# A change to a kernel

A Trainium2 kernel in raw Bass. Each change is traced through the code before it is run; then its result is given, and at the end why.

## The inputs

From the reference program:

~~~python
kernel_name = 'mk_adaln_d1_jaxref_r8_c929d4'
~~~

The reference program's inputs, by name, type and shape:

~~~text
L0_attn_x: float32 [16, 256, 128]
L0_attn_ln1_w: float32 [128]
L0_attn_Wq: float32 [128, 128]
L0_attn_Wk: float32 [128, 128]
L0_attn_Wv: float32 [128, 128]
L0_attn_rel_bias: float32 [32, 16]
L0_attn_scale: float32 [16]
L0_attn_Wo: float32 [128, 128]
L0_attn_ln2_w: float32 [128]
L0_attn_W1: float32 [128, 512]
L0_attn_W2: float32 [512, 128]
L0_ffn_gate_w: float32 [32, 128]
L0_ffn_w1: float32 [32, 128, 96]
L0_ffn_w3: float32 [32, 128, 96]
L0_ffn_w2: float32 [32, 96, 128]
L0_ffn_e_bias: float32 [32]
L0_c: float32 [16, 128]
L0_wmod: float32 [128, 768]
~~~

## The kernel

This version passes the check below. Parts that the changes do not touch are left out, as marked.

~~~python
from contextlib import ExitStack
import math
import numpy as np
import concourse.bass as bass
from concourse import mybir
ALU = mybir.AluOpType
ACT = mybir.ActivationFunctionType
F32 = mybir.dt.float32
BF16 = mybir.dt.bfloat16
I32 = mybir.dt.int32
U32 = mybir.dt.uint32
AX_X = mybir.AxisListType.X
RMAX = bass.bass_isa.ReduceOp.max
P = 128
NB, SEQ, D = 16, 256, 128
TPB = SEQ // P
NT = NB * TPB
# ... lines 18 to 20 left out
NE, TOPK, INNER = 32, 4, 96
# ... lines 22 to 26 left out
HW = SEQ + P
UW = 2 * HW
QH = 4
DW = 144
YROWS = NT * P * TOPK
PARTS = 2
FIRST_PART = 12
NV = PARTS * NE
REGION = max(FIRST_PART, NB - FIRST_PART) * SEQ + P
DUMMY = NV * REGION
XTILES = NT * TOPK + NV
XG = 4
# ... lines 39 to 46 stand in the diff
def bucket_one_hot():
# ... lines 48 to 57 left out
def build(nc, x, ln1_w, Wq, Wk, Wv, rel_bias, scale, Wo, ln2_w, W1, W2, gate_w, w1, w3, w2, e_bias, c, wmod,
          onehot, out):
    ctx = ExitStack()
    with ctx:
        def sb(name, shape, dt=F32):
            return ctx.enter_context(nc.sbuf_tensor(name, shape, dt))
        def sem(name):
            return ctx.enter_context(nc.semaphore(name))
        def dram(name, shape):
            return nc.dram_tensor(name, shape, F32, kind="Internal").ap()
        mod_rows = dram("mod_rows", (NB, 6 * D))
        dist_row = dram("dist_row", (H, RL))
# ... lines 70 to 75 stand in the diff
        rest = sb("rest", [P, P], BF16)
# ... lines 77 to 83 stand in the diff
        w2s = sb("w2s", [P, HID // P, D])
# ... lines 85 to 93 left out
        scT = sb("scT", [P, NB])
# ... lines 95 to 104 stand in the diff
        BIAS = sb("BIAS", [P, UNITS, UW])
# ... lines 106 to 110 left out
        var = sb("var", [P, NT])
        rstd = sb("rstd", [P, NT])
# ... lines 113 to 119 stand in the diff
        QKN = sb("QKN", [P, 2 * TPB * P])
# ... lines 121 to 125 left out
        QKT = YQ[:, NT * D:]
# ... lines 127 to 130 left out
        NARG = 2 * TPB * H + TPB
        arg = sb("arg", [P, NARG])
        rs = sb("rs", [P, NARG])
        nt1 = sb("nt1", [P, NARG])
# ... lines 135 to 141 stand in the diff
        yss = sb("yss", [P, NT])
        YN = sb("YN", [P, TPB, D])
        YNT = sb("YNT", [P, SEQ])
# ... lines 145 to 147 left out
        zt = XH
        hid_flat = [hid[i][:, :, :].rearrange("p c t -> p (c t)") for i in range(2)]
        mrow = hid_flat[1][0:NB, 0:6 * D].rearrange("b (m d) -> b m d", m=6)
# ... lines 151 to 159 stand in the diff
        score = sb("score", [P, TPB, NE])
        sel = sb("sel", [P, TPB, NE])
        top = sb("top", [P, TPB, 8])
        topi = sb("topi", [P, TPB, 8], U32)
        OH = [sb(f"OH{i}", [P, TPB, TOPK, NE], BF16) for i in range(2)]
        OHT = sb("OHT", [P, TPB, TOPK, NE])
# ... lines 166 to 196 stand in the diff
        xg = [PR[i][:, 0:XG * DW].rearrange("p (j w) -> p j w", w=DW) for i in range(4)]
# ... lines 198 to 203 left out
        G = [f[:, i * TPB * TOPK * D:(i + 1) * TPB * TOPK * D].rearrange("p (t k d) -> p t k d", t=TPB, k=TOPK)
# ... lines 205 to 209 left out
        PS = ctx.enter_context(nc.psum_tensor("PS", [P, 8, 512], F32))
        names = """ld_c ld_wm ident_ready ld_x0 ld_x ld_w ld_v ld_b ld_e pool_c pool_s pool_n
# ... lines 212 to 216 left out
            qkt_act qkt_dve qk_done l_ready g_max g_in g_dve exp_done pv_done yt_ready o2_done o3_done o4_done
# ... lines 218 to 227 stand in the diff
            return isinstance(b, int) and b in batches
        def bank(b, n=512, m=0):
            return PS[:, b, m:m + n]
        def pair_of(b, n):
# ... lines 232 to 244 stand in the diff
            eng.sem_inc(s["settled"], 1)
        class Steps:
            def __init__(self, eng, name, start=0, alone=False):
                self.eng, self.sem, self.n, self.at, self.alone = eng, s[name], start, 0, alone
# ... lines 249 to 252 left out
            def wait(self):
                self.eng.wait_ge(self.sem, self.at + self.n)
                if self.alone:
                    settle(self.eng)
# ... lines 257 to 273 left out
        def mean_var(dve, step, r, mean=mean, var=var, tmp=rstd, st1=st1, st2=st2):
# ... lines 275 to 283 left out
        def load_many(engine, table, at, top, n=8):
# ... lines 285 to 296 left out
        def _(sp):
# ... lines 298 to 343 left out
            sp.wait_ge(s["zero_ready"], 1)
# ... lines 345 to 353 stand in the diff
            sp.dma_start(w13v[:, :, 1, :], w3.rearrange("e d i -> d e i")).then_inc(s["ld_e"], 16)
            sp.wait_ge(s["zero_done"], 32)
            sp.wait_ge(s["pad_ready"], 1)
            def zero_behind(first):
                for row in load_many(mybir.EngineType.SP, pads, first, DUMMY):
# ... lines 359 to 365 stand in the diff
            def load_pair(rows, buf):
                for j in range(2 * XG):
# ... lines 368 to 375 stand in the diff
            def load_four(i):
                for pair in range(2):
                    rows = rows_at(i + 2 * pair + 4)
# ... lines 379 to 394 stand in the diff
            for b in range(NB):
                r = b % len(G)
                if b in (0, FIRST_PART):
                    slots = (FIRST_PART if b == 0 else NB) * TPB * TOPK
                    for g in range(SLOTS // 16):
                        sp.wait_ge(s[f"yst{g}"], 16 * 16 * (slots // SLOTS + (1 if g < slots % SLOTS // 16 else 0)))
                if b >= len(G):
                    sp.wait_ge(s[f"g_free{r}"], 1)
                sp.dma_start(G[r].rearrange("p t k d -> p (t k d)"), ysv[b]).then_inc(s[f"g_rows{r}"], 16)
        @block.gpsimd
        def _(pool):
# ... lines 406 to 417 left out
            pool.affine_select(out=rest[:, :], in_=rest[:, :], compare_op=ALU.is_ge, fill=0.0, base=0,
                               pattern=[[-1, P]], channel_multiplier=1)
            pool.memset(onesb[:, :], 1.0)
# ... lines 421 to 430 stand in the diff
            pool.memset(yidx[:, :].bitcast(F32), 0.0)
# ... lines 432 to 435 left out
            pool.memset(pad_row[:, :], 0.0).then_inc(s["zero_ready"], 1)
# ... lines 437 to 443 left out
            def scale_h(b, par):
                pool.wait_ge(s["xh_ready"], b + 1)
                settle(pool)
                pool.tensor_tensor(HB[par][:, :, :], XH[:, :, :], moda[:, bass.ds(b, 1), 1, :].to_broadcast([P, TPB, D]),
                                   ALU.mult).then_inc(s["h_scaled"], 1)
            def shift_h(b, par):
                pool.wait_ge(s["h_scaled"], b + 1)
                settle(pool)
                pool.tensor_tensor(HB[par][:, :, :], HB[par][:, :, :],
                                   moda[:, bass.ds(b, 1), 0, :].to_broadcast([P, TPB, D]), ALU.add).then_inc(s["h_ready"], 1)
# ... lines 454 to 571 left out
# ... lines 572 to 579 stand in the diff
                    for t in range(TPB):
                        for k in range(TOPK):
                            pool.indirect_dma_start(
# ... lines 583 to 596 stand in the diff
                            n = (half * groups + q) * YGROUP + j
# ... lines 598 to 606 stand in the diff
# ... lines 607 to 621 left out
            def raw(b, par):
                act.wait_ge(s["qkv_done"], b + 1)
                act.activation(RAW[par][:, :, :], PS[:, PRE:PRE + TPB, 0:3 * D], ACT.Copy).then_inc(s["raw_done"], 1)
# ... lines 625 to 694 left out
            def m_evac(b, n):
                act.wait_ge(s["m_t"], b + 1)
                act.activation(mT[n % 2], bank(0, SEQ), ACT.Copy).then_inc(s["m_tev"], 1)
# ... lines 698 to 708 left out
            def modulated(b, n, at_=4):
# ... lines 710 to 732 stand in the diff
                        for b, n in products:
                            y_squares(b, dust[n % 2])
                    elif not places:
                        for row in rows:
                            normal(*row, k)
                    relu(*batch)
                if places or not products:
                    for batch in rows:
                        normal(*batch, k)
# ... lines 742 to 763 stand in the diff
# ... lines 764 to 770 left out
            def a_T(i, par):
                act.wait_ge(s["at_pe"], i + 1)
                act.wait_ge(s["y_pe"], i + 1)
                act.activation(aT[par][0:INNER, :], PS[0:INNER, 2 + 2 * par, :], ACT.Copy).then_inc(s["at_act"], 1)
            act.sem_inc(s["at_act"], 2)
            def rows_ev(i, par):
                act.wait_ge(s["xt_pe"], i + 1)
                act.activation(xgT[par], bank(par), ACT.Copy).then_inc(s["xg_ev"], 1)
            def clear(n):
                if n < SLOTS // XG * LIVES:
# ... lines 781 to 787 stand in the diff
                    act.activation(yidx[:, m:m + XG].bitcast(F32), zero[:, :].to_broadcast([P, XG]), ACT.Copy
# ... lines 789 to 791 left out
            def step(i):
                if i + 1 < XSTEPS:
                    silu(i + 1, (i + 1) % 2)
                if i + 2 < XSTEPS:
                    rows_ev(i + 2, i % 2)
                a_T(i, i % 2)
                clear(i + 2)
# ... lines 799 to 807 left out
            for b in range(NB):
                act.wait_ge(s["acc_ready"], b + 1)
# ... lines 810 to 813 left out
        def _(pe):
# ... lines 815 to 861 left out
            def pair(b, par, j):
                if j == 0:
                    pe.wait_ge(s["qkt_act"], b + 1)
                if j == 2:
                    pe.wait_ge(s["qkt_dve"], b + 1)
                pe.wait_ge(s["l_ready"], b * UNITS + 2 * j + 2)
                for quad in range(QH):
                    r = slice(quad * QH * HD, (quad + 1) * QH * HD)
                    pe.matmul(bank(S_A + quad, SEQ), KT[par][r, 0:P], QM[par][r, j, :], start=True, stop=True)
                for quad in range(QH):
                    r = slice(quad * QH * HD, (quad + 1) * QH * HD)
                    last = pe.matmul(bank(S_A + quad, P, SEQ), KT[par][r, P:SEQ], QM[par][r, j, P:SEQ],
                                     start=True, stop=True)
                    if quad == 1:
                        last.then_inc(s["qk_done"], 1)
                last.then_inc(s["qk_done"], 1)
            def products(b, par, g, h_done=None):
# ... lines 879 to 1008 left out
            def ranks(b, n):
# ... lines 1010 to 1015 left out
# ... lines 1016 to 1022 stand in the diff
                    ranks(*places[0])
                if products:
                    hidden(*products[0])
                    m_transposes(*products[1])
                    mlp_out(*products[0])
                if products:
                    hidden(*products[1])
                    mlp_out(*products[1])
                for i, (b, n) in enumerate(rows):
                    row_transposes(b, n, b - 1, ROW_BANKS[i])
                if places:
                    ranks(*places[1])
                for i, batch in enumerate(rows):
                    scores(*batch, ROW_BANKS[i])
# ... lines 1037 to 1058 left out
            ranks(1, 1)
# ... lines 1060 to 1076 stand in the diff
            def rows_T(i, buf, turn):
                pe.wait_ge(s[f"x_rows{buf}"], 16 * XG * (turn + 1))
# ... lines 1079 to 1096 left out
            def down(i, par, experts):
                pe.wait_ge(s["at_act"], i + 1 + 2)
                pe.wait_ge(s["y_ev"], i * XG + XG)
# ... lines 1100 to 1107 left out
            def eight_steps(i, turn, now=None, ahead=None, left=XSTEPS):
                first = now is not None
                if first:
                    behind = []
                else:
                    ahead = experts(i + 1, 1)
                    behind = experts(i - 1, 1)
                    now = experts(i, 1)
                for n in range(8):
                    m, par = i + n, n % 2
                    if left >= n + 1:
                        gate_up(m + 1, 1 - par, ahead)
                    if left >= n + 2:
                        rows_T(m + 2, (n + 2) % 4, turn + (n + 2) // 4)
                    a_T(m, par)
                    if not first or n > 0:
                        down(m - 1, 1 - par, behind)
                    behind, now = now, ahead
                    if left >= n + 2 and n < 7:
                        ahead = experts(m + 2, 1)
            begin, ahead = experts(0, 1), experts(1, 1)
            rows_T(0, 0, 0)
# ... lines 1130 to 1136 stand in the diff
            pe.wait_ge(s["xg_ev"], XSTEPS)
            pe.wait_ge(s["y_ev"], XG * (XSTEPS + 2))
            n = 0
            for b in range(NB):
                if summed_on_pe(b):
                    r = b % len(G)
                    pe.wait_ge(s[f"g_rows{r}"], 16 * (b // len(G) + 1))
                    if n >= 4:
                        pe.wait_ge(s["acc_s"], n - 4 + 1)
                    for k in range(TOPK):
                        last = pe.matmul(bank(n % 4, SEQ), ident[:, :], G[r][:, :, k, :], start=(k == 0), stop=(k == TOPK - 1))
                    last.then_inc(s["ks_pe"], 1)
                    if b + len(G) < NB:
                        pe.wait_ge(s["ks_pe"], n + 1)
                        pe.sem_inc(s[f"g_free{r}"], 1)
                    n += 1
        @block.vector
        def _(dve):
            st = Steps(dve, "dve_s")
# ... lines 1156 to 1208 left out
            def plus_bias(b, u):
                dve.wait_ge(s["qk_done"], b * UNITS + u + 1)
                dve.wait_ge(s["exp_done"], b * UNITS + u + 1)
                at = S_A if u % 2 == 0 else S_B
# ... lines 1213 to 1358 left out
                sequence(b + 1, 0)
# ... lines 1360 to 1367 stand in the diff
                step = Steps(dve, "m_s")
                step.at = b * STEPS_M
                dve.wait_ge(s["m_z"], b + 1)
                for t in range(TPB):
                    c_ = b * TPB + t
                    root = rstd[:, c_:c_ + 1] if b < GROUP else rstd_g[:, 2 * TPB + j * TPB + t:2 * TPB + j * TPB + t + 1]
                    last = dve.scalar_tensor_tensor(zt[:, t, :], bank(3 + 4 * (n % 2), P, t * P), root,
# ... lines 1375 to 1381 stand in the diff
                step.wait()
# ... lines 1383 to 1386 left out
            def group_stats(g, first, n, nxt=()):
# ... lines 1388 to 1393 left out
                if nxt:
                    c_ = nxt[0][0] * TPB
                    dve.wait_ge(s["ys_ready"], nxt[1][0] + 1)
# ... lines 1397 to 1404 left out
            ids = nt1[:, 0:TPB * TOPK]
            oht = OHT[:, :, :, :].rearrange("p t k e -> p (t k) e")
            def pick(b, j):
# ... lines 1408 to 1436 left out
                step(dve.tensor_reduce(wsum[:, :], rk[:, :].rearrange("p (t k) -> p t k", t=TPB), AX_X, ALU.add))
# ... lines 1438 to 1444 stand in the diff
            def place(b, j):
# ... lines 1446 to 1448 left out
                step(dve.tensor_tensor(OHT[:, :, :, :], OH[j % 2][:, :, :, :],
                                       bank(6, TPB * NE, part_of(b) * TPB * NE).rearrange("p (t e) -> p t e", t=TPB).unsqueeze(2)
                                       .to_broadcast([P, TPB, TOPK, NE]), ALU.mult))
# ... lines 1452 to 1464 stand in the diff
                        place(*places[0])
                    if rows:
                        mlp_out(*rows[i], i)
                if rows:
                    group_stats(k, 0, 2 * TPB, pairs[k] if k < NPAIR else ())
# ... lines 1470 to 1475 stand in the diff
            pick(0, 0)
# ... lines 1477 to 1482 left out
            mlp_out(3, 3, 1)
# ... lines 1484 to 1547 stand in the diff
                if not first:
                    dve.wait_ge(s["y_ev"], i * XG - XG)
# ... lines 1550 to 1557 left out
            def y_evac(i, par, buf):
# ... lines 1559 to 1561 left out
                for k in range(XG):
                    dve.wait_ge(s["y_ev"], i * XG + (2 * XG + k))
# ... lines 1564 to 1566 left out
                    at_ = yidx[:, bass.ds(slots[k], 1)]
                    dve.tensor_tensor(at_, at_, tag[buf][:, k, 1:2], ALU.add).then_inc(s["y_ev"], 1)
            def step(i, n, left=XSTEPS):
                if left >= 1:
                    act_mul(i + 1, (n + 1) % 2)
                if left >= 2:
                    rows_ev(i + 2, (n + 2) % 4, first=at(i, 0, 1))
                if not at(i, 0):
                    y_evac(i - 1, (n + 1) % 2, (n + 3) % 4)
            for i in range(2):
                rows_ev(i, i, first=True)
# ... lines 1578 to 1584 stand in the diff
                i = XSTEPS - 4 + n
# ... lines 1586 to 1588 left out
            for b in range(NB):
                r, o = b % len(G), acc[b % 4]
# ... lines 1591 to 1597 stand in the diff
                    g = G[r]
                    dve.wait_ge(s[f"g_rows{r}"], 16 * (b // len(G) + 1))
                    dve.tensor_tensor(g[:, :, 0:2, :], g[:, :, 0:2, :], g[:, :, 2:4, :], ALU.add).then_inc(s["sum_s"], 1)
                    dve.wait_ge(s["sum_s"], 3 * m + 1)
                    dve.tensor_tensor(o, g[:, :, 0, :], g[:, :, 1, :], ALU.add).then_inc(s["sum_s"], 1)
# ... lines 1603 to 1609 stand in the diff
# ... lines 1610 to 1629 left out
~~~

## The check

Each version is built for the chip and then run in the instruction-level simulator with its race detector on. The run must end, and the outputs must be finite and agree with the reference within bounds. A version can fail by a data race, a semaphore race, a deadlock, NaN or inf, wrong values, a read of memory that it has not written, or a refusal by the build. The simulator fills memory that was never written with NaN and refuses most reads of bytes that still belong to an earlier tile. The race detector takes semaphore waits and drains, with what follows from them, as order. Queue order serves between TensorE's matmuls and transposes, except in the row-tile case below; on another engine it does not order a compute instruction's write after an earlier compute instruction's read, whatever the distance. It also counts as data races, when nothing orders them, two engines on one PSUM bank and 32-partition quadrant, reads included; two matmuls from different row tiles of one tiling mode into one bank and quadrant; and two Pool instructions in which different Q7 cores both read or both write the same 16 partitions, the cores being counted from each operand's start partition. A wait on an engine's compute instruction covers its earlier compute instructions. Most reads of SBUF or PSUM bytes last written under another tensor's name are refused, padding included.

## Change 1, to the kernel above

~~~diff
--- before.py
+++ after.py
@@ -39,8 +39,11 @@
 SLOTS = 64
 LIVES = YROWS // (SLOTS * P)
 YGROUP = 4
+PGROUPS = FIRST_PART * TPB * TOPK // YGROUP
 XSTEPS = XTILES // XG
 GROUP = 4
+BUFS = 8
+PTILES = [FIRST_PART * TPB * TOPK + NE, (NB - FIRST_PART) * TPB * TOPK + NE]
 NPAIR = NB // 2
 S_A, S_B = 0, 2
 PRE, CTX = 4, 6
@@ -70,6 +73,7 @@
         dist_rep = dram("dist_rep", (H, P, RL))
         xs = dram("xs", (DUMMY + P, DW))
         ys = dram("ys", (YROWS, D))
+        table = nc.dram_tensor("table", (PARTS, 4, P), I32, kind="Internal").ap()
         ident = sb("ident", [P, P])
         identb = sb("identb", [P, P], BF16)
         tri = sb("tri", [P, P], BF16)
@@ -77,7 +81,7 @@
         onesb = sb("onesb", [P, P], BF16)
         ones = sb("ones", [P, 1])
         iota_v = sb("iota_v", [P, NV])
-        tile_no = sb("tile_no", [P, 2])
+        tile_no = sb("tile_no", [P, 1])
         wqkv = sb("wqkv", [P, 3 * D])
         wo = sb("wo", [P, D])
         w1s = sb("w1s", [P, HID])
@@ -95,10 +99,11 @@
         relb = sb("relb", [NBUCKET, H])
         flagf = sb("flagf", [P, 4])
         flagi = sb("flagi", [1, 4], I32)
-        modb = sb("modb", [P, NB, 4, D])
-        mod_flat = modb[:, :, :, :].rearrange("p b m d -> p (b m d)")
-        moda = mod_flat[:, 0:NB * 2 * D].rearrange("p (b m d) -> p b m d", b=NB, m=2)
-        wm = mod_flat[:, NB * 2 * D:NB * 2 * D + 6 * D]
+        modb = sb("modb", [P, NB * 4 * D])
+        gates = [modb[:, i * NB * D:(i + 1) * NB * D].rearrange("p (b d) -> p b d", b=NB) for i in range(2)]
+        moda_flat = modb[:, 2 * NB * D:]
+        moda = moda_flat.rearrange("p (b m d) -> p b m d", b=NB, m=2)
+        wm = modb[:, 0:6 * D]
         X = sb("X", [P, NT, D])
         YQ = sb("YQ", [P, NT * D + GROUP * TPB * TOPK * DW])
         Y = YQ[:, 0:NT * D].rearrange("p (n d) -> p n d", d=D)
@@ -113,7 +118,8 @@
         st1 = sb("st1", [P, NT])
         st2 = sb("st2", [P, NT])
         XH = sb("XH", [P, TPB, D])
-        hT = [sb(f"hT{i}", [P, SEQ]) for i in range(2)]
+        early = sb("early", [P, 2 * SEQ + UW])
+        hT = [early[:, i * SEQ:(i + 1) * SEQ] for i in range(2)]
         HB = [sb(f"HB{i}", [P, TPB, D]) for i in range(2)]
         ssq = [sb(f"ssq{i}", [P, TPB]) for i in range(2)]
         hsq = sb("hsq", [P, TPB, D])
@@ -135,7 +141,7 @@
         nt2 = sb("nt2", [P, NARG])
         em = sb("em", [P, TPB])
         L = [sb(f"L{i}", [P, UW]) for i in range(2)]
-        LM = sb("LM", [P, UW])
+        LM = early[:, 2 * SEQ:]
         PR = [sb(f"PR{i}", [P, UW]) for i in range(4)]
         YT = sb("YT", [P, H // 4, SEQ])
         rden = sb("rden", [P, TPB, H])
@@ -151,9 +157,10 @@
         mtmp = hid_flat[1][0:NB, 6 * D:8 * D].rearrange("b (m d) -> b m d", m=2)
         oneh = hid_flat[0][0:NBUCKET, 0:RL]
         drow = hid_flat[0][0:H, RL:2 * RL]
-        h2_flat = [QKT[:, i * TPB * TOPK * DW:(i + 1) * TPB * TOPK * DW] for i in range(GROUP)]
+        ROWN = TPB * TOPK * DW
+        h2_flat = [f[:, i * ROWN:(i + 1) * ROWN] for f, n in ((QKT, 4), (moda_flat, 3), (early, 1)) for i in range(n)]
         ROWS = [f.rearrange("p (t k w) -> p t k w", t=TPB, k=TOPK) for f in h2_flat]
-        H2T = [PR[i][:, SEQ:2 * SEQ] for i in range(2)]
+        H2T = [YNT[:, :], YN[:, :, :].rearrange("p t d -> p (t d)")]
         XN = [QKN[:, i * SEQ:(i + 1) * SEQ].rearrange("p (t d) -> p t d", t=TPB) for i in range(2)]
         modT = sb("modT", [P, 2, NB])
         th = [sb(f"th{i}", [P, TPB, NE]) for i in range(2)]
@@ -166,31 +173,32 @@
         rank = sb("rank", [P, TPB, NE])
         rk = sb("rk", [P, TPB * TOPK])
         wsum = sb("wsum", [P, TPB])
-        posi = [sb(f"posi{i}", [P, TPB * TOPK], I32) for i in range(GROUP)]
+        posi = [sb(f"posi{i}", [P, TPB * TOPK], I32) for i in range(BUFS)]
         mean_g = sb("mean_g", [P, GROUP * TPB])
         rstd_g = sb("rstd_g", [P, GROUP * TPB])
         nmr_g = sb("nmr_g", [P, GROUP * TPB])
         var_g = sb("var_g", [P, GROUP * TPB])
         tg = [sb(f"tg{i}", [P, GROUP * TPB]) for i in range(3)]
         place_no = sb("place_no", [P, NT * TOPK])
-        group_no = sb("group_no", [P, 2])
-        cnt = sb("cnt", [P, NV])
+        group_no = sb("group_no", [P, 2 * PARTS])
+        cnt = sb("cnt", [P, NE])
         pads = sb("pads", [1, NV], I32)
-        over = sb("over", [P, 2])
-        ends = sb("ends", [P, NV])
-        endi = sb("endi", [P, 2, NV], I32)
-        edge = sb("edge", [P, 2, NV])
-        part = sb("part", [P, NV])
-        upto = sb("upto", [P, NV])
-        lead = sb("lead", [P, NV])
-        tend = sb("tend", [P, NV])
-        onesf = sb("onesf", [P, NV])
-        ge = sb("ge", [P, 2, NV])
-        gl = sb("gl", [P, 2, NV])
-        gp = sb("gp", [P, 2, NV])
-        gt = sb("gt", [P, NV])
-        late = sb("late", [P, 2])
-        tv = sb("tv", [P, 7])
+        over = sb("over", [P, 1])
+        ends = sb("ends", [P, NE])
+        endi = sb("endi", [P, 2, NE], I32)
+        edge = sb("edge", [P, 2, NE])
+        part = sb("part", [P, NE])
+        upto = sb("upto", [P, NE])
+        lead = sb("lead", [P, NE])
+        tend = sb("tend", [P, NE])
+        onesf = sb("onesf", [P, NE])
+        ge = sb("ge", [P, NE])
+        gl = sb("gl", [P, NE])
+        gp = sb("gp", [P, NE])
+        gt = sb("gt", [P, NE])
+        tsum = sb("tsum", [P, 4])
+        tpos = sb("tpos", [P, 2])
+        tv = sb("tv", [P, PARTS, 4], I32)
         treg = sb("treg", [1, 7, P], I32)
         pad_row = sb("pad_row", [P, DW])
         zero = sb("zero", [P, 1])
@@ -218,10 +226,10 @@
             ynt_ready o5_done y_ready
             c_s m_t m_tev m_hid relu_act w1_scaled m_z z_done
             m_s rt_s rg_s r_t r_tev r_lg r_bk r_th r_mask r_rank ln_ready xn_ready  pos_ready
-             cnt_pe zero_ready zero_done  x_rows0 x_rows1 x_rows2 x_rows3  tv_pe tv_ready t_ready tw_pe tw_ready
+             cnt_pe zero_ready zero_done  x_rows0 x_rows1 x_rows2 x_rows3  t_ready wr_t ld_t
             xt_pe xt_ev gu_pe sg_act a_dve at_pe at_act y_pe y_ev xg_ev yz yst0 yst1 yst2 yst3 pad_ready pad_done settled
-             acc_s sum_s acc_ready ost0 ost1 ost2 ost3 ks_pe scat0 scat1 scat2 scat3 h2_copies""".split()
-        names += [f"g_rows{i}" for i in range(len(G))] + [f"g_free{i}" for i in range(len(G))]
+             acc_s sum_s acc_ready ost0 ost1 ost2 ost3 ks_pe scat0 scat1 scat2 scat3 scat4 scat5 scat6 scat7 h2_copies""".split()
+        names += [f"g_rows{i}" for i in range(len(G))] + [f"g_free{i}" for i in range(NB - len(G))]
         s = {n: sem(n) for n in names}
         block = ctx.enter_context(nc.Block())
         def at(b, *batches):
@@ -232,13 +240,15 @@
             return [(b, n), (b + 1, n + 1)]
         ROW_BANKS = (0, 4)
         pairs = [pair_of(2 * k, 2 * (k % 2)) for k in range(NPAIR)]
+        def scattered(n, batches=NB):
+            return 16 * TPB * TOPK * len([b for b in range(batches) if b % BUFS == n])
         def part_of(b):
             return 0 if b < FIRST_PART else 1
         def all_turns(eng, turn, entered=False):
             def pair(k):
                 return pairs[k] if 0 <= k < NPAIR else []
             def one(k):
-                turn(pair(k), pair(k - 1), pair(k - 2) if k > 2 else [], pair(k + 1), k, (k - 1) // 2)
+                turn(pair(k), pair(k - 1), pair(k - 2) if k > 2 else [], pair(k + 1), k)
             for k in range(3 if entered else 2, NPAIR + 2):
                 one(k)
         def settle(eng):
@@ -345,9 +355,10 @@
             sp.dma_start(bass.AP(xs.tensor, (REGION - P) * DW, [[DW, P], [REGION * DW, NV], [1, DW]]),
                          pad_row[:, :].unsqueeze(1).to_broadcast([P, NV, DW])).then_inc(s["zero_done"], 16)
             sp.dma_start(xs[DUMMY:DUMMY + P, :], pad_row[:, :]).then_inc(s["zero_done"], 16)
-            sp.wait_ge(s["h_ready"], NB)
-            sp.dma_start(modb[:, :, :, :].rearrange("p b m d -> p b (m d)"),
-                         bass.AP(mod_rows.tensor, 2 * D, [[0, P], [6 * D, NB], [1, 4 * D]])).then_inc(s["ld_mod"], 16)
+            sp.wait_ge(s["md_pe"], 1)
+            for i in range(2):
+                sp.dma_start(gates[i], bass.AP(mod_rows.tensor, (2 + 3 * i) * D, [[0, P], [6 * D, NB], [1, D]])
+                             ).then_inc(s["ld_mod"], 16)
             sp.wait_ge(s["l_ready"], NB * UNITS + 2)
             w13v = w13.rearrange("p (e g i) -> p e g i", e=NE, g=2)
             sp.dma_start(w13v[:, :, 0, :], w1.rearrange("e d i -> d e i")).then_inc(s["ld_e"], 16)
@@ -359,7 +370,19 @@
                     sp.dma_start(xs[bass.ds(row, P), :], pad_row[:, :]).then_inc(s["pad_done"], 16)
             for first in range(0, NE, 8):
                 zero_behind(first)
-            sp.wait_ge(s["t_ready"], 1)
+            def table_out(part):
+                sp.wait_ge(s["t_ready"], part + 1)
+                sp.dma_start(table[part].rearrange("j p -> p j"), tv[:, part, :], allow_slow_non_contiguous=True).then_inc(s["wr_t"], 16)
+            def table_in(part):
+                sp.wait_ge(s["wr_t"], 16 * (part + 1))
+                n = 3 if part else 4
+                sp.dma_start(treg[0:1, part:part + 2 * n - 1:2, :], table[part:part + 1, 0:n, :]).then_inc(s["ld_t"], 16)
+                if part:
+                    g = slice(PGROUPS, SLOTS * LIVES // YGROUP)
+                    sp.dma_start(treg[0:1, 6, g], table[part:part + 1, 3, g]).then_inc(s["ld_t"], 16)
+            table_out(0)
+            table_in(0)
+            sp.wait_ge(s["ld_t"], 16)
             rows_of = treg[0:1, 2:4, :].rearrange("p a b -> p (a b)")
             def rows_at(i):
                 return load_many(mybir.EngineType.SP, rows_of, i * XG, DUMMY)
@@ -368,8 +391,8 @@
                     sp.dma_start(xg[buf + j // XG][:, j % XG, :],
                                  xs[bass.ds(rows[j], P), :]).then_inc(s[f"x_rows{buf + j // XG}"], 16)
             first, second = rows_at(0), rows_at(2)
-            for i in range(GROUP):
-                sp.wait_ge(s[f"scat{i}"], 16 * TPB * TOPK * FIRST_PART // GROUP)
+            for i in range(BUFS):
+                sp.wait_ge(s[f"scat{i}"], scattered(i, FIRST_PART))
             sp.wait_ge(s["pad_done"], 16 * NE)
             load_pair(first, 0)
             load_pair(second, 2)
@@ -379,16 +402,20 @@
                     sp.wait_ge(s["xt_ev"], i + 2 * pair + 2 + 2)
                     load_pair(rows, 2 * pair)
             sp.wait_ge(s["pad_ready"], 2)
-            early = FIRST_PART * TPB * TOPK // (4 * XG) - 1
-            for i in range(early):
-                for first in range(NE, NV, 8):
-                    if (first - NE) // 8 == i or i == 0 and (first - NE) // 8 >= early:
-                        zero_behind(first)
+            early_fours = PTILES[0] // (4 * XG) - 1
+            for i in range(early_fours):
+                if NE + 8 * i < NV:
+                    zero_behind(NE + 8 * i)
                 load_four(4 * i)
-            for i in range(GROUP):
-                sp.wait_ge(s[f"scat{i}"], 16 * NT * TOPK // GROUP)
+                if i == early_fours - 3:
+                    table_out(1)
+                if i == early_fours - 2:
+                    table_in(1)
+            for i in range(BUFS):
+                sp.wait_ge(s[f"scat{i}"], scattered(i))
             sp.wait_ge(s["pad_done"], 16 * NV)
-            with sp.Fori(early, XSTEPS // 4 - 1) as four:
+            sp.wait_ge(s["ld_t"], 48)
+            with sp.Fori(early_fours, XSTEPS // 4 - 1) as four:
                 load_four(four * 4)
             sp.wait_ge(s["y_ev"], XG * (XSTEPS + 2))
             ysv = ys[0:YROWS, :].rearrange("(b p t k) d -> b p (t k d)", b=NB, t=TPB, p=P)
@@ -421,10 +448,11 @@
             pool.memset(ones[:, :], 1.0)
             pool.memset(onesf[:, :], 1.0)
             pool.iota(iota_v[:, :], [[1, NV]], base=0, channel_multiplier=0, allow_small_or_imprecise_dtypes=True)
-            pool.iota(tile_no[:, :], [[P, 2]], base=0, channel_multiplier=1, allow_small_or_imprecise_dtypes=True)
+            pool.iota(tile_no[:, :], [[0, 1]], base=0, channel_multiplier=1, allow_small_or_imprecise_dtypes=True)
             pool.iota(place_no[:, :], [[P * TPB * TOPK, NB], [1, TPB * TOPK]], base=0, channel_multiplier=TPB * TOPK,
                       allow_small_or_imprecise_dtypes=True)
-            for j, first in enumerate((YGROUP - 1, YGROUP + 2 * XG)):
+            for j, first in enumerate((YGROUP - 1, YGROUP + 2 * XG, YGROUP - 1 - YGROUP * PGROUPS,
+                                       YGROUP + 2 * XG + PTILES[0] - YGROUP * PGROUPS)):
                 pool.iota(group_no[:, j:j + 1], [[0, 1]], base=first, channel_multiplier=YGROUP,
                           allow_small_or_imprecise_dtypes=True)
             pool.memset(zero[:, :], 0.0)
@@ -572,8 +600,8 @@
             for left in range(4, -1, -1):
                 sequence(NB - 1 - left, left % 2 ^ 1, left)
             def scatter(g):
-                for j in range(GROUP):
-                    b = g * GROUP + j
+                for j in range(BUFS):
+                    b = g * BUFS + j
                     pool.wait_ge(s["pos_ready"], b + 1)
                     pool.wait_ge(s["h2_copies"], b + 1)
                     settle(pool)
@@ -583,14 +611,16 @@
                                 out=xs, out_offset=bass.IndirectOffsetOnAxis(
                                     ap=posi[j][:, t * TOPK + k:t * TOPK + k + 1], axis=0),
                                 in_=ROWS[j][:, t, k, :], in_offset=None).then_inc(s[f"scat{j}"], 16)
-            with pool.Fori(0, NB // GROUP) as g:
+            with pool.Fori(0, NB // BUFS) as g:
                 scatter(g)
             def y_rows(life):
                 for half in range(2):
                     groups = SLOTS // YGROUP // 2
                     for q in range(groups):
                         m = life * (2 * groups) + half * groups + q
-                        ends_at = pool.value_load(passes_of[:, bass.ds(m, 1)], min_val=1, max_val=XG * (XSTEPS + 2))
+                        if m == PGROUPS:
+                            pool.wait_ge(s["ld_t"], 48)
+                        ends_at = pool.value_load(passes_of[:, m:m + 1], min_val=1, max_val=XG * (XSTEPS + 2))
                         pool.wait_ge(s["y_ev"], ends_at)
                         settle(pool)
                         for j in range(YGROUP):
@@ -598,9 +628,9 @@
                             pool.indirect_dma_start(
                                 out=ys, out_offset=bass.IndirectOffsetOnAxis(ap=yidx[:, n:n + 1], axis=0),
                                 in_=YQ[:, n * D:(n + 1) * D], in_offset=None).then_inc(s[f"yst{n // 16}"], 16)
-            pool.wait_ge(s["tw_ready"], 1)
+            pool.wait_ge(s["ld_t"], 16)
             passes_of = treg[0:1, 6, :]
-            with pool.Fori(0, LIVES) as life:
+            for life in range(LIVES):
                 y_rows(life)
         @block.scalar
         def _(act):
@@ -710,23 +740,23 @@
                 act.wait_ge(s["r_t"], b + 1)
                 act.activation(H2T[n % 2], bank(at_, SEQ), ACT.Identity, bias=modT[:, 0, b:b + 1], scale=modT[:, 1, b:b + 1]
                                ).then_inc(s["r_tev"], 1)
-            def scored(b, n, used):
+            def scored(b, n):
                 act.wait_ge(s["r_lg"], b + 1)
-                if not at(b, 0, 1, 2, 3):
-                    act.wait_ge(s[f"scat{n}"], used * (16 * TPB * TOPK))
+                if b >= BUFS:
+                    act.wait_ge(s[f"scat{b % BUFS}"], scattered(b % BUFS, b))
                 act.activation(th[n % 2][:, :, :].rearrange("p t e -> p (t e)"), bank(5, TPB * NE),
                                ACT.Tanh, scale=0.5).then_inc(s["r_th"], 1)
-            def routed(b, n, used):
+            def routed(b, n):
                 modulated(b, n)
-                scored(b, n, used)
+                scored(b, n)
             def copies(b, n, at_=4):
                 act.wait_ge(s["r_bk"], b + 1)
-                act.activation(ROWS[n][:, :, :, 0:D], bank(at_, SEQ).rearrange("p (t d) -> p t d", t=TPB).unsqueeze(2)
+                act.activation(ROWS[b % BUFS][:, :, :, 0:D], bank(at_, SEQ).rearrange("p (t d) -> p t d", t=TPB).unsqueeze(2)
                                .to_broadcast([P, TPB, TOPK, D]), ACT.Copy)
-                act.activation(ROWS[n][:, :, :, D + 1], place_no[:, bass.ds(b * TPB * TOPK, TPB * TOPK)]
+                act.activation(ROWS[b % BUFS][:, :, :, D + 1], place_no[:, bass.ds(b * TPB * TOPK, TPB * TOPK)]
                                .rearrange("p (t k) -> p t k", t=TPB), ACT.Copy).then_inc(s["h2_copies"], 1)
             dust = [m[:, :, :].rearrange("p t d -> p (t d)") for m in (hsq, HB[0])]
-            def turn(products, rows, places, nxt, k, used):
+            def turn(products, rows, places, nxt, k):
                 for i, batch in enumerate(products):
                     m_evac(*batch)
                     if i == 0:
@@ -742,22 +772,23 @@
                 for i, batch in enumerate(rows):
                     modulated(*batch, ROW_BANKS[i])
                 for i, batch in enumerate(rows):
-                    scored(*batch, used)
+                    scored(*batch)
                     copies(*batch, ROW_BANKS[i])
             m_evac(0, 0)
             context(NB - 1, 1)
             relu(0, 0)
             yn_T(NB - 1)
+            act.activation(LM, zero[:, :].to_broadcast([P, UW]), ACT.Copy)
             m_evac(1, 1)
             normal(0, 0, 0)
             relu(1, 1)
-            routed(0, 0, 0)
+            routed(0, 0)
             copies(0, 0)
             m_evac(2, 2)
             relu(2, 2)
             m_evac(3, 3)
             normal(1, 1, 1)
-            routed(1, 1, 0)
+            routed(1, 1)
             relu(3, 3)
             copies(1, 1)
             all_turns(act, turn)
@@ -781,7 +812,7 @@
                     m = n * XG % SLOTS
                     if n == NT // XG:
                         for j in range(GROUP):
-                            act.wait_ge(s[f"scat{j}"], 16 * NT * TOPK // GROUP)
+                            act.wait_ge(s[f"scat{j}"], scattered(j))
                     if n >= SLOTS // XG and m % 16 == 0:
                         act.wait_ge(s[f"yst{m // 16}"], 16 * 16)
                     act.activation(YQ[:, m * D:(m + XG) * D], zero[:, :].to_broadcast([P, XG * D]), ACT.Copy)
@@ -1016,7 +1047,7 @@
                 count(2 * half, tri, OH[n % 2][:, 0, :, :], start=at(b, 0))
                 count(2 * half + 1, onesb, OH[n % 2][:, 0, :, :])
                 count(2 * half + 1, tri, OH[n % 2][:, 1, :, :]).then_inc(s["r_rank"], 1)
-            def turn(products, rows, places, nxt, k, used):
+            def turn(products, rows, places, nxt, k):
                 if products:
                     m_transposes(*products[0])
                 if places:
@@ -1060,17 +1091,8 @@
             all_turns(pe, turn)
             pe.wait_ge(s["pos_ready"], NB)
             all_before(NB - 1, PARTS - 1).then_inc(s["cnt_pe"], 1)
-            pe.wait_ge(s["tv_ready"], 1)
             pe.wait_ge(s["h2_copies"], NB)
-            for j in range(4):
-                last = pe.matmul(PS[0:1, 1, j * P:(j + 1) * P], tv[:, j:j + 1], ident[:, :], start=True, stop=True)
-            last.then_inc(s["tv_pe"], 1)
-            pe.wait_ge(s["tv_ready"], 2)
-            for j in range(3):
-                last = pe.matmul(PS[0:1, 0, j * P:(j + 1) * P], tv[:, 4 + j:5 + j], ident[:, :], start=True, stop=True)
-            last.then_inc(s["tw_pe"], 1)
-            pe.wait_ge(s["t_ready"], 1)
-            pe.wait_ge(s["tw_ready"], 1)
+            pe.wait_ge(s["ld_t"], 16)
             pe.wait_ge(s["ld_e"], 32)
             e_of = treg[0:1, 0:2, :].rearrange("p a b -> p (a b)")
             w2f = w2e[:, :, :].rearrange("i e d -> i (e d)")
@@ -1130,7 +1152,10 @@
             rows_T(1, 1, 0)
             gate_up(0, 0, begin)
             eight_steps(0, 0, begin, ahead)
-            with pe.Fori(1, XSTEPS // 8 - 1) as eight:
+            with pe.Fori(1, PTILES[0] // (8 * XG) - 1) as eight:
+                eight_steps(eight * 8, eight * 2)
+            pe.wait_ge(s["ld_t"], 48)
+            with pe.Fori(PTILES[0] // (8 * XG) - 1, XSTEPS // 8 - 1) as eight:
                 eight_steps(eight * 8, eight * 2)
             eight_steps(XSTEPS - 8, XSTEPS // 4 - 2, left=7)
             down(XSTEPS - 1, 1, experts(XSTEPS - 1, 1))
@@ -1360,8 +1385,8 @@
             for left in range(4, -1, -1):
                 sequence(NB - 1 - left, left % 2 ^ 1, left=left)
             normalize(NB - 1)
-            dve.wait_ge(s["ld_mod"], 16)
-            dve.wait_ge(s["h_scaled"], NB)
+            dve.wait_ge(s["ld_mod"], 32)
+            dve.wait_ge(s["h_ready"], NB)
             dve.wait_ge(s["yr_ready"], 1)
             STEPS_M, STEPS_R, STEPS_G = 4, 11, 15
             def mlp_out(b, n, j):
@@ -1375,7 +1400,7 @@
                                                     tok1(Y, b, t), ALU.mult, ALU.add)
                 last.then_inc(s["z_done"], 1)
                 dve.wait_ge(s["z_done"], b + 1 + 1)
-                step(dve.tensor_tensor(zt[:, :, :], zt[:, :, :], modb[:, bass.ds(b, 1), 0, :].to_broadcast([P, TPB, D]),
+                step(dve.tensor_tensor(zt[:, :, :], zt[:, :, :], gates[0][:, bass.ds(b, 1), :].to_broadcast([P, TPB, D]),
                                        ALU.mult))
                 step.wait()
                 step(dve.tensor_tensor(tok(X, b, 0, TPB), tok(X, b, 0, TPB), zt[:, :, :], ALU.add))
@@ -1438,7 +1463,7 @@
                 step.wait()
                 step(dve.reciprocal(wsum[:, :], wsum[:, :]))
                 step.wait()
-                dve.tensor_tensor(ROWS[j][:, :, :, D],
+                dve.tensor_tensor(ROWS[b % BUFS][:, :, :, D],
                                   rk[:, :].rearrange("p (t k) -> p t k", t=TPB),
                                   wsum[:, :].unsqueeze(2).to_broadcast([P, TPB, TOPK]), ALU.mult)
                 assert step.n == STEPS_R - 2, step.n
@@ -1452,13 +1477,64 @@
                 step.wait()
                 step(dve.tensor_reduce(rk[:, :], oht, AX_X, ALU.add))
                 step.wait()
-                dve.scalar_tensor_tensor(posi[j][:, :], ids, float(REGION), rk[:, :], ALU.mult, ALU.add
+                dve.scalar_tensor_tensor(posi[b % BUFS][:, :], ids, float(REGION), rk[:, :], ALU.mult, ALU.add
                                          ).then_inc(s["pos_ready"], 1)
                 assert step.n == STEPS_R, step.n
                 if b == FIRST_PART:
                     dve.scalar_tensor_tensor(pads[:, 0:NE], iota_v[0:1, 0:NE], float(REGION), PS[0:1, 6, 0:NE],
                                              ALU.mult, ALU.add).then_inc(s["pad_ready"], 1)
-            def turn(products, rows, places, nxt, k, used):
+            def counted(p):
+                st(dve.tensor_copy(cnt[:, :], bank(6, NE, p * TPB * NE)))
+            def table_ends():
+                st.wait()
+                st(dve.tensor_tensor_scan(ends[:, :], onesf[:, :], cnt[:, :], 0.0, ALU.mult, ALU.add))
+                st.wait()
+                for j in range(2):
+                    last = dve.tensor_scalar(endi[:, j, :], ends[:, :], float(j * (P - 1)), None, ALU.add)
+                st(last)
+                st.wait()
+                st(dve.tensor_scalar(endi[:, :, :], endi[:, :, :], 7, None, ALU.logical_shift_right))
+                st.wait()
+                st(dve.tensor_copy(edge[:, :, :], endi[:, :, :]))
+                st.wait()
+                st(dve.tensor_tensor(part[:, :], edge[:, 1, :], edge[:, 0, :], ALU.subtract))
+                st.wait()
+                st(dve.tensor_tensor_scan(upto[:, :], onesf[:, :], part[:, :], 0.0, ALU.mult, ALU.add))
+                st(dve.scalar_tensor_tensor(lead[:, :], part[:, :], float(-P), cnt[:, :], ALU.mult, ALU.subtract))
+                st.wait()
+                st(dve.tensor_tensor(tend[:, :], edge[:, 0, :], upto[:, :], ALU.add))
+                st(dve.tensor_scalar(lead[:, :], lead[:, :], float(REGION), None, ALU.add))
+            def table_rows(p):
+                st.wait()
+                st(dve.tensor_scalar(ge[:, :], tend[:, :], tile_no[:, 0:1], None, ALU.is_le))
+                st(dve.tensor_scalar(gt[:, :], edge[:, 0, :], group_no[:, 2 * p:2 * p + 1], None, ALU.is_le))
+                st.wait()
+                st(dve.tensor_reduce(tsum[:, 0:1], ge[:, :], AX_X, ALU.add))
+                st(dve.tensor_tensor(gl[:, :], ge[:, :], lead[:, :], ALU.mult))
+                st(dve.tensor_tensor(gp[:, :], ge[:, :], part[:, :], ALU.mult))
+                st(dve.tensor_tensor(gt[:, :], gt[:, :], part[:, :], ALU.mult))
+                st.wait()
+                st(dve.tensor_reduce(tsum[:, 1:2], gl[:, :], AX_X, ALU.add))
+                st(dve.tensor_reduce(tsum[:, 2:3], gp[:, :], AX_X, ALU.add))
+                st(dve.tensor_reduce(tsum[:, 3:4], gt[:, :], AX_X, ALU.add))
+                st(dve.tensor_scalar(over[:, :], tsum[:, 0:1], float(NE), None, ALU.is_ge))
+                dve.tensor_scalar(tv[:, p, 0:1], tsum[:, 0:1], float(NE - 1), None, ALU.min)
+                st.wait()
+                st(dve.scalar_tensor_tensor(tpos[:, 0:1], tile_no[:, :], float(P), tsum[:, 1:2], ALU.mult, ALU.add))
+                st(dve.tensor_tensor(tpos[:, 1:2], tile_no[:, :], tsum[:, 2:3], ALU.subtract))
+                dve.scalar_tensor_tensor(tv[:, p, 3:4], tsum[:, 3:4], 1.0, group_no[:, 2 * p + 1:2 * p + 2], ALU.mult, ALU.add)
+                st.wait()
+                st(dve.scalar_tensor_tensor(tpos[:, 0:1], over[:, :], float(DUMMY), tpos[:, 0:1], ALU.mult, ALU.add))
+                st(dve.scalar_tensor_tensor(tpos[:, 1:2], over[:, :], float(YROWS // P), tpos[:, 1:2], ALU.mult, ALU.add))
+                st.wait()
+                dve.tensor_scalar(tv[:, p, 1:2], tpos[:, 0:1], float(p * NE * REGION), float(DUMMY), ALU.add, ALU.min)
+                st(dve.tensor_scalar(tpos[:, 1:2], tpos[:, 1:2], float(p * YGROUP * PGROUPS), float(YROWS // P), ALU.add,
+                                     ALU.min))
+                st.wait()
+                st(dve.tensor_scalar(over[:, :], tpos[:, 1:2], float(SLOTS), float(-SLOTS), ALU.is_ge, ALU.mult))
+                st.wait()
+                dve.tensor_tensor(tv[:, p, 2:3], tpos[:, 1:2], over[:, :], ALU.add).then_inc(s["t_ready"], 1)
+            def turn(products, rows, places, nxt, k):
                 for i in range(2):
                     if places and i == 0:
                         pick(*places[0])
@@ -1470,6 +1546,10 @@
                 if places:
                     pick(*places[1])
                     place(*places[1])
+                    if places[0][0] == FIRST_PART:
+                        counted(0)
+                        table_ends()
+                        table_rows(0)
             mlp_out(0, 0, 0)
             group_stats(0, 0, TPB)
             y_rows(NB - 1)
@@ -1484,64 +1564,10 @@
             group_stats(2, 0, 2 * TPB, pairs[2])
             all_turns(dve, turn, entered=True)
             dve.wait_ge(s["cnt_pe"], 1)
-            st(dve.tensor_copy(cnt[:, :].rearrange("p (h e) -> p h e", h=PARTS),
-                               bank(6, PARTS * TPB * NE).rearrange("p (h t e) -> p h t e", h=PARTS, t=TPB)[:, :, 0, :]))
-            st.wait()
-            dve.scalar_tensor_tensor(pads[:, NE:], iota_v[0:1, NE:], float(REGION), cnt[0:1, NE:], ALU.mult, ALU.add
+            counted(1)
+            dve.scalar_tensor_tensor(pads[:, NE:], iota_v[0:1, NE:], float(REGION), cnt[0:1, :], ALU.mult, ALU.add
                                      ).then_inc(s["pad_ready"], 1)
-            st(dve.tensor_tensor_scan(ends[:, :], onesf[:, :], cnt[:, :], 0.0, ALU.mult, ALU.add))
-            st.wait()
-            for j in range(2):
-                last = dve.tensor_scalar(endi[:, j, :], ends[:, :], float(j * (P - 1)), None, ALU.add)
-            st(last)
-            st.wait()
-            st(dve.tensor_scalar(endi[:, :, :], endi[:, :, :], 7, None, ALU.logical_shift_right))
-            st.wait()
-            st(dve.tensor_copy(edge[:, :, :], endi[:, :, :]))
-            st.wait()
-            st(dve.tensor_tensor(part[:, :], edge[:, 1, :], edge[:, 0, :], ALU.subtract))
-            st.wait()
-            st(dve.tensor_tensor_scan(upto[:, :], onesf[:, :], part[:, :], 0.0, ALU.mult, ALU.add))
-            st(dve.scalar_tensor_tensor(lead[:, :], part[:, :], float(-P), cnt[:, :], ALU.mult, ALU.subtract))
-            st.wait()
-            st(dve.tensor_tensor(tend[:, :], edge[:, 0, :], upto[:, :], ALU.add))
-            st(dve.tensor_scalar(lead[:, :], lead[:, :], float(REGION), None, ALU.add))
-            st.wait()
-            for j in range(2):
-                last = dve.tensor_scalar(ge[:, j, :], tend[:, :], tile_no[:, j:j + 1], None, ALU.is_le)
-            st(last)
-            st.wait()
-            st(dve.tensor_tensor(gl[:, :, :], ge[:, :, :], lead[:, :].unsqueeze(1).to_broadcast([P, 2, NV]), ALU.mult))
-            st(dve.tensor_reduce(tv[:, 0:2], ge[:, :, :], AX_X, ALU.add))
-            st.wait()
-            st(dve.tensor_reduce(nt2[:, 0:2], gl[:, :, :], AX_X, ALU.add))
-            st(dve.tensor_scalar(tv[:, 0:2], tv[:, 0:2], float(NV - 1), None, ALU.min))
-            st.wait()
-            st(dve.scalar_tensor_tensor(nt1[:, 0:2], tile_no[:, :], float(P), nt2[:, 0:2], ALU.mult, ALU.add))
-            st(dve.tensor_scalar(over[:, :], tv[:, 0:2], float(NE), float(-NE), ALU.is_ge, ALU.mult))
-            st.wait()
-            dve.tensor_tensor(tv[:, 0:2], tv[:, 0:2], over[:, :], ALU.add)
-            dve.tensor_scalar(tv[:, 2:4], nt1[:, 0:2], float(DUMMY), None, ALU.min).then_inc(s["tv_ready"], 1)
-            st(dve.tensor_tensor(gp[:, :, :], ge[:, :, :], part[:, :].unsqueeze(1).to_broadcast([P, 2, NV]), ALU.mult))
-            st(dve.tensor_scalar(gt[:, :], edge[:, 0, :], group_no[:, 0:1], None, ALU.is_le))
-            st.wait()
-            st(dve.tensor_reduce(rk[:, 0:2], gp[:, :, :], AX_X, ALU.add))
-            st(dve.tensor_tensor(gt[:, :], gt[:, :], part[:, :], ALU.mult))
-            st.wait()
-            st(dve.tensor_tensor(wsum[:, :], tile_no[:, :], rk[:, 0:2], ALU.subtract))
-            st(dve.tensor_reduce(rk[:, 2:3], gt[:, :], AX_X, ALU.add))
-            st.wait()
-            st(dve.tensor_scalar(wsum[:, :], wsum[:, :], float(YROWS // P), None, ALU.min))
-            st(dve.tensor_tensor(tv[:, 6:7], rk[:, 2:3], group_no[:, 1:2], ALU.add))
-            st.wait()
-            st(dve.tensor_scalar(late[:, :], wsum[:, :], float(SLOTS), float(-SLOTS), ALU.is_ge, ALU.mult))
-            dve.wait_ge(s["tv_pe"], 1)
-            dve.tensor_copy(treg[:, 0:4, :].rearrange("p a b -> p (a b)"), PS[0:1, 1, :]).then_inc(s["t_ready"], 1)
-            st.wait()
-            dve.tensor_tensor(tv[:, 4:6], wsum[:, :], late[:, :], ALU.add).then_inc(s["tv_ready"], 1)
-            dve.wait_ge(s["tw_pe"], 1)
-            dve.tensor_copy(treg[:, 4:7, :].rearrange("p a b -> p (a b)"), PS[0:1, 0, 0:3 * P]).then_inc(s["tw_ready"], 1)
-            dve.wait_ge(s["tw_ready"], 1)
+            dve.wait_ge(s["ld_t"], 16)
             slots_of = treg[0:1, 4:6, :].rearrange("p a b -> p (a b)")
             def rows_ev(i, buf, first=False):
                 dve.wait_ge(s["xt_pe"], i + 1)
@@ -1578,7 +1604,15 @@
             act_mul(0, 0)
             for i in range(4):
                 step(i, i)
-            with dve.Fori(1, XSTEPS // 4 - 1) as four:
+                if i == 1:
+                    table_ends()
+                if i == 2:
+                    table_rows(1)
+            with dve.Fori(1, PTILES[0] // (4 * XG)) as four:
+                for n in range(4):
+                    step(four * 4 + n, n)
+            dve.wait_ge(s["ld_t"], 48)
+            with dve.Fori(PTILES[0] // (4 * XG), XSTEPS // 4 - 1) as four:
                 for n in range(4):
                     step(four * 4 + n, n)
             for n in range(4):
@@ -1591,7 +1625,7 @@
                 if summed_on_pe(b):
                     dve.wait_ge(s["ks_pe"], n + 1)
                     dve.tensor_tensor(o, bank(n % 4, SEQ).rearrange("p (t d) -> p t d", t=TPB),
-                                      modb[:, b:b + 1, 3, :].to_broadcast([P, TPB, D]), ALU.mult).then_inc(s["acc_s"], 1)
+                                      gates[1][:, b:b + 1, :].to_broadcast([P, TPB, D]), ALU.mult).then_inc(s["acc_s"], 1)
                     n += 1
                     dve.wait_ge(s["acc_s"], n)
                 else:
@@ -1603,7 +1637,7 @@
                     dve.wait_ge(s["sum_s"], 3 * m + 2)
                     if b + len(G) < NB:
                         dve.sem_inc(s[f"g_free{r}"], 1)
-                    dve.tensor_tensor(o, o, modb[:, b:b + 1, 3, :].to_broadcast([P, TPB, D]), ALU.mult).then_inc(s["sum_s"], 1)
+                    dve.tensor_tensor(o, o, gates[1][:, b:b + 1, :].to_broadcast([P, TPB, D]), ALU.mult).then_inc(s["sum_s"], 1)
                     m += 1
                     dve.wait_ge(s["sum_s"], 3 * m)
                 dve.tensor_tensor(tok(X, b, 0, TPB), tok(X, b, 0, TPB), o, ALU.add).then_inc(s["acc_ready"], 1)
~~~

### Trace

1. Hunks in order.
 - Constants: `PGROUPS` = 12·2·4/4 = 24, `BUFS` = 8, `PTILES` = [128, 64].
 - DRAM `table` [2,4,128] I32 is added, and `tile_no` shrinks to one column.
 - `modb` is flattened into `gates` (columns 0:4096) and `moda` (4096:8192), with `wm` at 0:768.
 - `early` holds hT and LM. `h2_flat` gives eight ROWS buffers, and `H2T` moves from PR to YNT and YN.
 - Eight `posi`. The table tensors shrink from NV to NE columns, and `tsum`, `tpos` and an I32 `tv` are added.
 - Semaphores: `tv_pe`, `tv_ready`, `tw_pe` and `tw_ready` go. `wr_t`, `ld_t` and `scat4`..`scat7` come, and the `g_free` count changes.
 - SP: gates load on `md_pe`, `table_out`/`table_in`, new `early_fours` loop.
 - Pool: `group_no` gets four columns, scatter runs over 8 buffers, and `y_rows` is unrolled.
 - ACT: `scored` waits per buffer, and LM is zeroed.
 - PE: the table matmuls go, and its loop is split by `ld_t`.
 - DVE: `counted`, `table_ends` and `table_rows` run once per part. The loops are split and `gates` is read.

2. Do the new ROWS fit? `ROWN` = 2·4·144 = 1152. QKT has 4·1152 = 4608 columns for four. `moda_flat` has 4096 for three (3456), and `early` has 512 + 768 = 1280 for one. All fit. The pad columns 130..143 of ROWS[7] lie in hT or LM bytes, and `act.activation(LM, zero[:, :]...)` fills LM under the same tensor name before use. moda is overwritten at batch 4, whose copies follow DVE work that comes after `dve.wait_ge(s["h_ready"], NB)`, and that wait covers Pool's readers.

3. Is buffer reuse ordered? For b = 8, `scored` waits on `scat0` for `scattered(0, 8)` = 16·8·1 = 128, before it raises `r_th`. For b = 15 it waits on `scat7` for 128. Batch b's own scatter needs `pos_ready` b+1, so its increments cannot help meet that wait. SP's first wait is 256 on `scat0`..`scat3` (batches 0..3 and 8..11) and 128 on `scat4`..`scat7` (batches 4..7). These are exact. Of the ROWS buffers, the clear at n = 8 touches only those in QKT, hence `scat0`..`scat3` at 256.

4. Does H2T in YNT/YN collide? Act writes YNT in `modulated(0, 0)` after `yn_T(NB-1)` and after `r_t` 1. The PE order between the last reader of YNT and the first row transposes is in left-out lines 1037 to 1058, so it stays unjudged. The move does free PR for xg loads that now overlap batches 12..15.

5. Table loads. Part 0: `treg[0:1, 0:7:2, :]` takes rows 0, 2, 4, 6 from four table rows, and `ld_t` reaches 16. Part 1: `treg[0:1, 1:6:2, :]` takes rows 1, 3, 5, and row 6 elements 24:32 come separately, making 48. Part 1's DMAs are issued only after SP has itself passed `ld_t` 16, so waits at 16 cannot be met by mixed increments. The Trainium skill's DMA page says only the full increment proves landing; 48 is the total of three DMAs, so it is full for each.

6. Do readers stay inside part 0 before 48?
 - SP: `early_fours` = 7, last `load_four(24)` calls `rows_at(30)`, entries 120..127.
 - PE: `Fori(1, 3)`, last m = 23, `experts(25)` reads 100..103, and step 24 onward is after `ld_t` 48.
 - DVE: `Fori(1, 8)` reaches step 31, `y_evac(30)` reads from entry 120.
 - Pool: m < 24 reads elements 0..23, and m = 24 waits for 48.
 All stay disjoint from the part 1 writes.

7. Could the table deadlock? SP reaches `table_out(1)` after `load_four(16)`, having loaded steps up to 23. DVE raises `t_ready` to 2 after its step 2, which needs `xt_pe` 5, and step 4's rows come from `load_four(0)`. That load needs `pad_ready` 2, raised by DVE before its steps. `table_in(1)` comes after `load_four(20)`, and DVE needs 48 only at step 32. Pads: i = 0..3 covers experts 32, 40, 48, 56, so `pad_done` reaches 16·64. No cycle.

8. `gates` load: wm shares columns 0:768 with `gates[0]`, and `sp.wait_ge(s["md_pe"], 1)` stands for its PE readers. Whether mod_rows is already written is decided in left-out lines 298 to 343. The `g_free` names: r = b − len(G) or a smaller index is always below NB − len(G) when one is needed, so no name is missing.

9. `counted(0)` in the turn with `places[0][0] == 12` reads bank 6 columns 0:32 after `place(13)`, which reads the same bank. The next `ranks(14)` needs the mask of `pick(14)`, later on DVE. The exact PE wait is left out. The same columns were already used for `pads` at b = 12.

10. `table_ends` begins with `st.wait()`, so its scan of `cnt` is ordered after `counted`. Inside `table_rows`, `tsum[:, 1:4]` is waited for before `tpos` and before `tv[:, p, 3:4]` reads column 3. But `over` and `tv[:, p, 0:1]` read column 0 in the group after a wait, which also holds. `t_ready` on the last instruction covers the earlier untracked `tv` writes.

11. What about the other reader of `cnt`? The removed text was the `cnt` copy, then `st.wait()`, then the write of `pads[:, NE:]`. The new text is `counted(1)`, whose whole body is `st(dve.tensor_copy(cnt[:, :], bank(6, NE, p * TPB * NE)))`, followed at once by `dve.scalar_tensor_tensor(pads[:, NE:], ..., cnt[0:1, :], ALU.mult, ALU.add)`. The copy writes `cnt` on all partitions, and the next DVE instruction reads partition 0 of the same 32 columns. No wait stands between. The next `st.wait()` is in `table_ends`, after step 1, which is too late.

12. Does something else order the pair? `dve.wait_ge(s["cnt_pe"], 1)` precedes both. The printed `st(...)` uses everywhere need a separate `st.wait()` before dependent reads, so the call alone supplies only the increment; its body is left out. The skill's VectorE page warns that the DRAIN does not make a same-engine read-after-write safe and that a semaphore is needed. Between compute instructions, the check grants queue order only to TensorE's matmuls and transposes, except in the row-tile case. The pair is adjacent on every schedule.

13. Weighing: steps 4, 8 and 9 rest on unseen lines and show no fault. The unordered read of `cnt` is certain in the printed code and is a race on SBUF. It would be reported before stale pad rows could matter as wrong values. The forecast is a data race on `cnt` between the copy in `counted(1)` and the `pads` write.

Verdict before the run: it fails with a data race (chance of passing: 5 in 100).

### Result

The version failed with a data race.

~~~text
RaceCondition: Single-core race (core 0)
READ(cnt) without proper synchronization with prior op WRITE(cnt) which is DVE instruction #930, but this READ is only synchronized with DVE instructions through #929.
Prior Instruction I-12092 : DVE TensorCopy wait:S[cnt_pe]>=1 out=[dt.float32@cnt_set:[[32, 128], [1, 32]]] in=[dt.float32@PS_set+3136:[[4096, 128], [1, 32]]]  update:S[dve_s]++1
Current Instruction I-12093 : DVE TensorScalarPtr out=[dt.int32@pads_set+32:[[64, 1], [1, 32]]] in=[dt.float32@iota_v_set+32:[[64, 1], [1, 32]], 3200, dt.float32@cnt_set:[[32, 1], [1, 32]]] op0=AluOpType.mult reverse0=False op1=AluOpType.add reverse1=False apply_transpose=False is_tensor_scalar_addr=False is_scalar_tensor_tensor=True is_tensor_tensor_scan=False negate_second_output=False  update:S[pad_ready]++1
~~~

## Trying a fix

Steps 11 and 12 found this fault. The message confirms it: I-12092, DVE instruction #930, writes `cnt` and raises only `dve_s`, while I-12093, the `pads[:, NE:]` write, reads `cnt` synchronized only through #929. The missing `st.wait()` belongs between the two calls.

~~~diff
--- before.py
+++ after.py
@@ -1566,4 +1566,5 @@
             dve.wait_ge(s["cnt_pe"], 1)
             counted(1)
+            st.wait()
             dve.scalar_tensor_tensor(pads[:, NE:], iota_v[0:1, NE:], float(REGION), cnt[0:1, :], ALU.mult, ALU.add
                                      ).then_inc(s["pad_ready"], 1)
~~~

The added wait asks for the `dve_s` increment attached to the `cnt` copy, so the read by the `pads` write is ordered behind it. No increment is added and every count stays as it was. `table_ends` keeps its own wait, and `table_rows` is already separated by waits. The remaining risk is a fault that this race hid, in the expert loops, the part 1 table loads or the `ld_t` 48 waits; the printed counts there hold, though some bank use is unseen. Chance of passing: 77 in 100.

The patched version passed the check.

The run confirms that the added `st.wait()` removes the reported race, and the check found no other fault behind it; the patched version was not run on a chip. The wait cures the fault: it orders a read that truly depends on the copy, and gives up no part of the change. The printed code shows no second place to mend: `table_ends` already opens with its own wait.

## Why change 1 failed

Queue order on VectorE does not order a dependent read behind the write before it; the check's rules say so. The Trainium skill's VectorE page agrees: the DRAIN does not make a same-engine read-after-write safe, and a `tensor_copy` of a just-written tile's tail saw about the last 32 bf16 columns stale. A chip is therefore likely harmed: stale counts would give part 1 wrong pad row addresses (not run). Before the change an inline `st.wait()` after the copy protected the read.

The trace in hindsight. The verdict was right. Step 11 decided it, and step 12 rightly excluded any other order.

Step 6 has two false points about PE. The first is "`experts(25)` reads 100..103": the call stands under `n < 7`, so in `Fori(1, 3)` the last one is at m = 22, `experts(24)`, and with `XG` = 4 entries to a step that is likely 96..99. The second is "step 24 onward is after `ld_t` 48": `gate_up(m + 1, 1 - par, ahead)` at m = 23 is step 24's, and it is issued before that wait, with those part 0 entries. The conclusion, that PE stays inside part 0, survives.

Steps 4, 8, 9 and part of 12 rested on left-out lines. The patched version keeps those parts unchanged, so its pass settles their doubts for the check: YNT reuse, the gates load and the bank 6 read. It settles nothing about a chip. The trace named no second fault.

To carry over. When an inline VectorE sequence is split into helpers, list each removed wait and the accesses that it ordered, and check that a wait or a drain still orders each pair that depends on it, whether the two stand in one helper, in two, or in a helper and its caller.
